# A change to a kernel

A Trainium2 kernel in raw Bass for eight cores. Each change is traced through the code before it is run; then its result is given, and at the end why.

## The inputs

From the reference program:

~~~python
kernel_name = 'mk_seq_postln_d1_jaxref_1024_ce3937'
def setup_inputs(seed: int = 0):
    np.random.seed(seed)
    _w = jnp.asarray
    def _L0_attn_setup():
        import jax, jax.numpy as jnp
        import numpy as np
        HEADS = 16
        NUM_CHUNKS = 8
        key = jax.random.key(seed)
        ks = jax.random.split(key, 6)
        B, T, C = (4, 4096, 1024)
        s = 1.0 / np.sqrt(C)
        x = jax.random.normal(ks[0], (B, T, C), jnp.float32)
        Wqkv = jax.random.normal(ks[1], (3 * C, C), jnp.float32) * s
        Wout = jax.random.normal(ks[2], (C, C), jnp.float32) * s
        bout = jnp.zeros((C,), jnp.float32)
        Wl1 = jax.random.normal(ks[3], (64, 1), jnp.float32)
        bl1 = jnp.zeros((64,), jnp.float32)
        Wl2 = jax.random.normal(ks[4], (HEADS, 64), jnp.float32) * 0.125
        bl2 = jnp.zeros((HEADS,), jnp.float32)
        return dict(x=x, Wqkv=Wqkv, Wout=Wout, bout=bout, Wl1=Wl1, bl1=bl1, Wl2=Wl2, bl2=bl2)
    _L0_attn_in = _L0_attn_setup()
    def _L0_ffn_setup():
        import jax, jax.numpy as jnp
        import numpy as np
        E = 8
        key = jax.random.key(seed)
        k0, k1, k2, k3 = jax.random.split(key, 4)
        B, S, H, F = (4, 4096, 1024, 4096)
        x = jax.random.normal(k0, (B, S, H), jnp.float32)
        Wr = jax.random.normal(k1, (E, H), jnp.float32) * 0.02
        W1 = jax.random.normal(k2, (E, H, F), jnp.float32) * 0.02
        b1 = jnp.zeros((E, F), jnp.float32)
        W2 = jax.random.normal(k3, (E, F, H), jnp.float32) * 0.02
        b2 = jnp.zeros((E, H), jnp.float32)
        return {'x': x, 'Wr': Wr, 'W1': W1, 'b1': b1, 'W2': W2, 'b2': b2}
    _L0_ffn_in = _L0_ffn_setup()
    _d = {
        "L0_attn_x": _L0_attn_in["x"],
        "L0_attn_Wqkv": _L0_attn_in["Wqkv"],
        "L0_attn_Wout": _L0_attn_in["Wout"],
        "L0_attn_bout": _L0_attn_in["bout"],
        "L0_attn_Wl1": _L0_attn_in["Wl1"],
        "L0_attn_bl1": _L0_attn_in["bl1"],
        "L0_attn_Wl2": _L0_attn_in["Wl2"],
        "L0_attn_bl2": _L0_attn_in["bl2"],
        "L0_ffn_Wr": _L0_ffn_in["Wr"],
        "L0_ffn_W1": _L0_ffn_in["W1"],
        "L0_ffn_b1": _L0_ffn_in["b1"],
        "L0_ffn_W2": _L0_ffn_in["W2"],
        "L0_ffn_b2": _L0_ffn_in["b2"],
    }
    _x0 = _d["L0_attn_x"]
    _d["L0_attn_x"] = jax.random.normal(jax.random.fold_in(jax.random.key(seed), 1), (8, 2048, 1024), dtype=_x0.dtype)
    del _x0
    return _d
~~~

## The kernel

This version passes the check below. Parts that the changes do not touch are left out, as marked.

~~~python
import numpy as np
import ml_dtypes
import concourse.bass as bass
import concourse.mybir as mybir
from concourse.bass_utils import run_bass_kernel_spmd
F32 = mybir.dt.float32
BF16 = mybir.dt.bfloat16
I32 = mybir.dt.int32
AF = mybir.ActivationFunctionType
ALU = mybir.AluOpType
AX = mybir.AxisListType
T = 2048
C = 1024
H = 16
FF = 4096
NE = 8
EPS = 1e-5
MAGIC = 0x5F1FFFF9
K1 = 0.703952253
K2 = 2.38924456
NP = 32
NU = 64
NT = 16
HS = 68
SEM_NAMES = (
    "cst", "lc", "c_id", "bout_in", "b2_in", "pos", "iota", "logpos", "h1", "small",
    "lam_mm", "lam", "lam0", "lsplit", "c_sel", "warm", "x0c", "l0_mm", "l0_out", "v1_mm", "v1_out", "ln_set",
    "tr_mm", "tr_out", "b6_mm", "b6_out", "b7_mm", "b7_out", "sc_mm", "av_mm", "av_out",
    "mx", "ex", "rc", "psc", "xb", "bn", "mv", "lnv", "rs", "nw", "nrm", "nrmb",
    "h_mm", "gelu", "y_mm", "z2", "rt_mm", "rt_sb", "rtt_mm", "rsm", "rex", "p7", "nmr",
    "x1t0", "x1t1", "x1id", "xb2", "bn2", "mv2", "lnv2", "rs2", "nrm2",
) + tuple(f"wq{j}" for j in range(8)) + tuple(f"wk{j}" for j in range(8)) \
  + tuple(f"wv{n}" for n in range(4)) + tuple(f"wo{n}" for n in range(4)) \
  + tuple(f"xt{b}{n}" for b in range(2) for n in range(4)) \
  + tuple(f"xs{n}" for n in range(2)) \
  + tuple(f"xr_in{i}" for i in range(6)) + tuple(f"z_st{i}" for i in range(6)) \
  + tuple(f"w1img{i}" for i in range(4)) + tuple(f"w2img{i}" for i in range(8)) \
  + tuple(f"w1_in{i}" for i in range(4)) + tuple(f"w2_in{i}" for i in range(8)) \
  + tuple(f"x1_in{i}" for i in range(2)) + tuple(f"out{i}" for i in range(4))
WO_HS = [21 + 2 * w for w in range(16)] + [53, 57, 59, 61, 63, 64, 65, 66]
WO_BY_HS = {i: w for w, i in enumerate(WO_HS)}
LN1_HS = [WO_HS[2 * t + 1] + 1 for t in range(12)]
LN1_BY_HS = {i: t for t, i in enumerate(LN1_HS)}
Z1_STEP = {(i + 1) // 2: t for t, i in enumerate(LN1_HS[:11])}
X1_DMA = 9
X1_STEP = {(i + 1) // 2 + 1: t for t, i in enumerate(LN1_HS[:X1_DMA])}
X1_BY_HS = {66: 9, 67: 10}
SLOT = [(t + 2) % 6 for t in range(NT)]
TURN = [SLOT[:t].count(SLOT[t]) for t in range(NT)]
def x_chunk_at(i):
    s, r = divmod(i - 2, 16)
    return (s + 1, r // 2) if 1 <= s <= 2 and r in (0, 2, 4, 6) else None
TR_USERS = []
B6_USERS = []
B7_USERS = []
for i in range(HS):
    g, odd = divmod(i, 2)
    if i >= 4:
        TR_USERS.append(("t", i - 4))
    if not odd:
        if g < NP:
            B6_USERS.append(("q", g))
            B7_USERS += [("l", g), ("k", g)] if g else [("k", g)]
    else:
        if g == 0:
            B6_USERS.append(("v", 0))
        if 0 < g < NP - 1:
            B6_USERS.append(("v", g + 1))
    if i in WO_BY_HS:
        B7_USERS.append(("wo", WO_BY_HS[i]))
    if i in X1_BY_HS:
        TR_USERS.append(("x1", X1_BY_HS[i]))
B7_USERS += [("wo", w) for w in range(24, 32)]
TR_USERS += [("x1", t) for t in range(11, 16)]
TR_AT = {b: n + 1 for n, b in enumerate(TR_USERS)}
B6_AT = {b: n + 1 for n, b in enumerate(B6_USERS)}
B7_AT = {b: n + 1 for n, b in enumerate(B7_USERS)}
def build_nc():
    nc = bass.Bass("TRN2", target_bir_lowering=False, dynamic_dma_scratch_size=16384)
    x_d = nc.dram_tensor("x", [T, C], F32, kind="ExternalInput")
    xt_d = nc.dram_tensor("xt", [4, 128, 4096], F32, kind="ExternalInput")
    wqk_d = nc.dram_tensor("wqk", [16, 128, 1024], F32, kind="ExternalInput")
    wv_d = nc.dram_tensor("wv", [4, 128, 2048], F32, kind="ExternalInput")
    wo_d = nc.dram_tensor("wo", [4, 128, 2048], F32, kind="ExternalInput")
    bout_d = nc.dram_tensor("bout", [C], F32, kind="ExternalInput")
    cst_d = nc.dram_tensor("cst", [128, 160], F32, kind="ExternalInput")
    lc_d = nc.dram_tensor("lc", [128, 88], F32, kind="ExternalInput")
    w1_d = nc.dram_tensor("w1", [C, FF], F32, kind="ExternalInput")
    w2_d = nc.dram_tensor("w2", [FF, C], F32, kind="ExternalInput")
    b2_d = nc.dram_tensor("b2", [C], F32, kind="ExternalInput")
    out_d = nc.dram_tensor("out", [T, C], F32, kind="ExternalOutput")
    w1img_d = nc.dram_tensor("w1img", [128, 32768], BF16, kind="Internal")
    w2img_d = nc.dram_tensor("w2img", [128, 32768], BF16, kind="Internal")
    z1_d = nc.dram_tensor("z1d", [T, C], F32, kind="Internal")
# ... lines 95 to 100 left out
    A = nc.alloc_sbuf_tensor
# ... lines 102 to 141 left out
    x1bf = at("x1bf", [128, 2048], BF16, offset=a_w2 + 28672)
    woT = at("woT", [128, 8192], BF16, offset=a_w2 + 32768)
    aoT = at("aoT", [128, 8192], BF16, offset=a_w2 + 49152)
    xring = at("xring", [128, 4096], F32, offset=a_w1f)
# ... lines 146 to 152 left out
    sc_ps = nc.alloc_psum_tensor("sc_ps", [128, 2048], F32)
    tr_ps = nc.alloc_psum_tensor("tr_ps", [128, 1024], BF16)
    av_ps = nc.alloc_psum_tensor("av_ps", [128, 512], F32)
    b6_ps = nc.alloc_psum_tensor("b6_ps", [128, 512], F32)
    b7_ps = nc.alloc_psum_tensor("b7_ps", [128, 512], F32)
    y_ps = (tr_ps[:, :].bitcast(F32), av_ps[:, :], b6_ps[:, :], b7_ps[:, :])
    sem = {s: nc.alloc_semaphore(name=s) for s in SEM_NAMES}
    def ap(t, row, np_, p0, c0, *dims):
        return bass.AP(t, p0 * row + c0, [[row, np_], *[list(d) for d in dims]])
    def xa(t, jh=None):
        buf, o = (xring, SLOT[t] * 1024) if SLOT[t] < 4 else (xres, (SLOT[t] - 4) * 1024)
        if jh is None:
            return buf[:, o:o + 1024]
        return buf[:, o + jh * 512:o + jh * 512 + 512]
    def xf(t, jh=None):
        o = (t % 2) * 1024
        if jh is None:
            return xres[:, o:o + 1024]
        return xres[:, o + jh * 512:o + jh * 512 + 512]
    def rows(d, t):
        return bass.AP(d, t * 128 * 1024, [[1024, 128], [1, 1024]])
    W1_PLACE = (2, 0, 1)
    def w1_at(f, cc):
        fb, f8 = divmod(f, 8)
        if fb == 3:
            return w1f[:, cc * 1024 + f8 * 128:cc * 1024 + f8 * 128 + 128]
        o = W1_PLACE[fb] * 8192 + cc * 1024 + f8 * 128
        return w1r[:, o:o + 128]
    W2_PLACE = (0, 1, 2, 4, 5, 6, 7, 3)
    def w2_at(f, jh):
        o = W2_PLACE[f // 4] * 4096 + (f % 4) * 1024 + jh * 512
        return w2sb[:, o:o + 512]
    def sync_program(e):
# ... lines 186 to 190 left out
        for step in range(36):
            if step == 31:
                e.wait_ge(sem["b6_mm"], B6_AT[("v", 31)])
                w1_load(e, 0)
            if step == 5:
                e.wait_ge(sem["x0c"], 2)
            if 5 <= step < 11:
                e.wait_ge(sem["b7_out"], B7_AT[("k", step)])
                if step == 7:
                    e.dma_start(bbc[:, :], bass.AP(bout_d, 0, [[0, 128], [1, 1024]])).then_inc(sem["bout_in"], 16)
# ... lines 201 to 207 left out
            if step == 31:
                e.wait_ge(sem["b7_mm"], B7_AT[("k", 31)])
                w1_load(e, 1)
                w1_load(e, 2)
# ... lines 212 to 218 left out
        z1_store(e, 14)
        e.wait_ge(sem["b7_mm"], B7_AT[("wo", 31)])
        for n in range(3, 7):
            w2_load(e, n)
        z1_store(e, 15)
        e.wait_ge(sem["xb"], 16)
        e.dma_start(bbc[:, :], bass.AP(b2_d, 0, [[0, 128], [1, 1024]])).then_inc(sem["b2_in"], 16)
        e.wait_ge(sem["tr_mm"], TR_AT[("x1", 15)])
        w2_load(e, 7)
        for t in range(2):
# ... lines 229 to 239 left out
                e.dma_start(xf(t), rows(z1_d, t + 2)).then_inc(sem[f"x1_in{t % 2}"], 16)
        for n in range(4):
            e.wait_ge(sem[f"out{n}"], 128)
        e.nop()
    def xs_load(e, n):
        e.dma_start(xring[:, n * 1024:n * 1024 + 1024],
                    bass.AP(xt_d, n * 1024, [[4096, 128], [1, 1024]])).then_inc(sem[f"xs{n}"], 16)
    def x1_dma(e, t):
        s, tt = divmod(t, 4)
        e.wait_ge(sem["nrm"], t + 1)
        e.dma_start_transpose(ap(x1T, 16384, 128, 0, s * 4096 + tt * 128, (512, 8), (1, 128)),
                              x1bf[:, (t % 2) * 1024:(t % 2) * 1024 + 1024]).then_inc(sem[f"x1t{t % 2}"], 16)
    def w1_load(e, fb):
        e.wait_ge(sem[f"w1img{fb}"], 128)
        e.dma_start(w1r[:, W1_PLACE[fb] * 8192:W1_PLACE[fb] * 8192 + 8192],
                    bass.AP(w1img_d, fb * 8192, [[32768, 128], [1, 8192]])).then_inc(sem[f"w1_in{fb}"], 16)
    def z1_store(e, t):
        e.wait_ge(sem["b7_out"], B7_AT[("wo", 2 * t + 1)])
        e.dma_start(rows(z1_d, t), xa(t)).then_inc(sem[f"z_st{SLOT[t]}"], 16)
    def xa_load(e, t):
        if t >= 6:
            e.wait_ge(sem["nrm"], t - 5)
            e.wait_ge(sem[f"z_st{SLOT[t]}"], 16 * TURN[t])
        e.dma_start(xa(t), rows(x_d, t)).then_inc(sem[f"xr_in{SLOT[t]}"], 16)
    def w2_load(e, n):
        e.wait_ge(sem[f"w2img{n}"], 64)
        e.dma_start(w2sb[:, W2_PLACE[n] * 4096:W2_PLACE[n] * 4096 + 4096],
                    bass.AP(w2img_d, n * 4096, [[32768, 128], [1, 4096]])).then_inc(sem[f"w2_in{n}"], 16)
    def xt_load(e, s, n):
        o = (s % 2) * 4096 + n * 1024
        e.dma_start(xT[:, o:o + 1024], bass.AP(xt_d, s * 128 * 4096 + n * 1024, [[4096, 128], [1, 1024]])).then_inc(
            sem[f"xt{s % 2}{n}"], 16)
    def wq_load(e, j):
        e.dma_start(wqkvT[:, j * 1024:j * 1024 + 1024], bass.AP(wqk_d, j * 128 * 1024, [[1024, 128], [1, 1024]])).then_inc(
            sem[f"wq{j}"], 16)
    def wk_load(e, j):
        e.dma_start(wqkvT[:, (8 + j) * 1024:(8 + j) * 1024 + 1024],
                    bass.AP(wqk_d, (8 + j) * 128 * 1024, [[1024, 128], [1, 1024]])).then_inc(sem[f"wk{j}"], 16)
    def wv_load(e, n):
        e.dma_start(wqkvT[:, 16384 + n * 2048:16384 + n * 2048 + 2048],
                    bass.AP(wv_d, n * 128 * 2048, [[2048, 128], [1, 2048]])).then_inc(sem[f"wv{n}"], 16)
    def wo_load(e, n):
        e.dma_start(woT[:, n * 2048:n * 2048 + 2048],
                    bass.AP(wo_d, n * 128 * 2048, [[2048, 128], [1, 2048]])).then_inc(sem[f"wo{n}"], 16)
    def gpsimd_program(e):
        wq_load(e, 0)
# ... lines 286 to 297 left out
        wv_load(e, 2)
        wv_load(e, 3)
        for j in range(4, 8):
            wq_load(e, j)
            wk_load(e, j)
        for n in range(4):
            xt_load(e, 1, n)
        for n in range(4):
            wo_load(e, n)
        for i in range(HS):
            g, odd = divmod(i, 2)
            u = i - 2
            if x_chunk_at(i) is not None:
                s, n = x_chunk_at(i)
                if n == 0:
                    e.wait_ge(sem["b6_mm"], B6_AT[("q", 8 * (s - 2) + 7)])
                    e.wait_ge(sem["b7_mm"], B7_AT[("k", 8 * (s - 2) + 7)])
                xt_load(e, s, n)
            if i in LN1_BY_HS:
                nmr_1(e, LN1_BY_HS[i])
            if 14 <= i < 66:
                image_dma(e, i - 14)
            if 0 <= u < NU:
                e.wait_ge(sem["rc"], u + 1)
                for j in range(4):
                    q = pex[:, (u % 4) * 1024 + j * 256:(u % 4) * 1024 + j * 256 + 256]
                    k = e.tensor_scalar(q, q, rr[:, (u % 2) * 4 + j:(u % 2) * 4 + j + 1], 1.0, ALU.mult, ALU.mult)
                k.then_inc(sem["psc"], 1)
            if i >= 17 and i % 4 == 1:
                add_bout(e, (i - 17) // 4)
        for t in range(13, 16):
            add_bout(e, t)
        e.wait_ge(sem["b7_out"], B7_AT[("k", 31)])
        e.wait_ge(sem["tr_mm"], TR_AT[("t", 63)])
        e.wait_ge(sem["av_mm"], 32)
        for f in range(12):
            e.dma_start(w2sb[:, f * 1024:f * 1024 + 1024],
                        bass.AP(w2_d, f * 128 * C, [[C, 128], [1, 1024]])).then_inc(sem[f"w2_in{f // 4}"], 16)
        for t in range(12, 16):
            nmr_1(e, t)
    def nmr_1(e, t):
        if t < 12:
            e.wait_ge(sem["rs"], t + 1)
        else:
            e.wait_ge(sem["nw"], 9 * (t - 11))
        e.tensor_scalar(nmr[:, t:t + 1], mv[:, 2 * t:2 * t + 1], rstd[:, t:t + 1], -1.0, ALU.mult, ALU.mult).then_inc(sem["nmr"], 1)
    def image_dma(e, n):
        if n < 32:
            fb, cc = divmod(n, 8)
            e.dma_start(bass.AP(w1img_d, fb * 8192 + cc * 1024, [[32768, 128], [1, 1024]]),
                        bass.AP(w1_d, cc * 128 * FF + fb * 1024, [[FF, 128], [1, 1024]])).then_inc(sem[f"w1img{fb}"], 16)
        else:
            f = n - 20
            e.dma_start(bass.AP(w2img_d, f * 1024, [[32768, 128], [1, 1024]]),
                        bass.AP(w2_d, f * 128 * C, [[C, 128], [1, 1024]])).then_inc(sem[f"w2img{f // 4}"], 16)
    def add_bout(e, t):
        if t == 0:
            e.wait_ge(sem["bout_in"], 16)
        e.wait_ge(sem[f"xr_in{SLOT[t]}"], 16 * (TURN[t] + 1))
        e.tensor_tensor(xa(t), xa(t), bbc[:, :], ALU.add).then_inc(sem["xb"], 1)
    def tensor_program(e):
        def mm(out, lhsT, rhs, start, stop):
            return e.matmul(out, lhsT, rhs, start=start, stop=stop, skip_group_check=True)
        def tr_bank(unit):
            if TR_AT[unit] > 1:
                e.wait_ge(sem["tr_out"], TR_AT[unit] - 1)
        def b6_bank(unit):
            if B6_AT[unit] > 1:
                e.wait_ge(sem["b6_out"], B6_AT[unit] - 1)
        def b7_bank(unit):
            if B7_AT[unit] > 1:
                e.wait_ge(sem["b7_out"], B7_AT[unit] - 1)
        def eight(dst, src):
            for cc in range(8):
                i = e.transpose(dst[:, cc * 128:cc * 128 + 128], src(cc), identbf[:, :])
            return i
        def x1_transpose(t):
            tr_bank(("x1", t))
            if t < 12:
                e.wait_ge(sem["nrm"], t + 1)
            else:
                e.wait_ge(sem["nrmb"], t - 11)
            o = (t % 2) * 1024
            eight(tr_ps, lambda cc: x1bf[:, o + cc * 128:o + cc * 128 + 128]).then_inc(sem["tr_mm"], 1)
        def xt_ready(s, n):
            e.wait_ge(sem[f"xt{s % 2}{n}"], 16 * (s // 2 + (1 if s % 2 or n >= 2 else 0)))
        def xT_at(s, cc, c0, n):
            o = (s % 2) * 4096 + cc * 512 + c0
            return xT[:, o:o + n]
        def q_unit(g):
            s, p = divmod(g, 8)
            b6_bank(("q", g))
            if s == 0:
                e.wait_ge(sem[f"wq{p}"], 16)
            for cc in range(8):
                if s and p == 0 and cc % 2 == 0:
                    xt_ready(s, cc // 2)
                i = mm(b6_ps[:, :], wqkvT[:, p * 1024 + cc * 128:p * 1024 + cc * 128 + 128], xT_at(s, cc, 0, 512), cc == 0, cc == 7)
            i.then_inc(sem["b6_mm"], 1)
        def zeros(n):
            for _ in range(n):
                mm(av_ps[:, :], pex[:, 512:640], pex[:, 0:512], True, True)
        def first_qk():
            def q(*ccs):
                for cc in ccs:
                    i = mm(b6_ps[:, :], wqkvT[:, cc * 128:cc * 128 + 128], xT_at(0, cc, 0, 512), cc == 0, cc == 7)
                return i
            def k(*ccs):
                for cc in ccs:
                    i = mm(b7_ps[:, :], wqkvT[:, 8192 + cc * 128:8192 + cc * 128 + 128], xT_at(0, cc, 0, 512), cc == 0, cc == 7)
                return i
            e.wait_ge(sem["warm"], 1)
# ... lines 410 to 425 left out
            xt_ready(0, 3)
            q(6, 7).then_inc(sem["b6_mm"], 1)
            k(6, 7).then_inc(sem["b7_mm"], 1)
            e.wait_ge(sem["c_sel"], 16)
            e.wait_ge(sem["lsplit"], 5)
            mm(av_ps[:, :], sel[:, 0:128], lamq[:, 0:512], True, True).then_inc(sem["l0_mm"], 1)
        def k_unit(g):
            s, p = divmod(g, 8)
            b7_bank(("k", g))
            if s == 0:
                e.wait_ge(sem[f"wk{p}"], 16)
            for cc in range(8):
                o = (8 + p) * 1024 + cc * 128
                i = mm(b7_ps[:, :], wqkvT[:, o:o + 128], xT_at(s, cc, 0, 512), cc == 0, cc == 7)
            i.then_inc(sem["b7_mm"], 1)
        def v_unit(m):
            s, r = divmod(m, 8)
            hv, tt = divmod(r, 4)
            if m != 1:
                b6_bank(("v", m))
            if m < 4:
                bank = y_ps[0] if m == 1 else b6_ps
                a, half = divmod(m, 2)
                e.wait_ge(sem[f"wv{a}"], 16)
                for t2 in range(2):
                    for cc in range(8):
                        o = 16384 + a * 2048 + cc * 256
                        i = mm(bank[:, t2 * 256:t2 * 256 + 256], xT_at(0, cc, (2 * half + t2) * 128, 128),
                               wqkvT[:, o:o + 256], cc == 0, cc == 7)
            else:
                for cc in range(8):
                    if s and r == 0 and cc % 2 == 0:
                        xt_ready(s, cc // 2)
                    if m == 4 and cc % 4 == 0:
                        e.wait_ge(sem[f"wv{2 + cc // 4}"], 16)
                    wv = ap(wqkvT, 24576, 128, 0, 16384 + cc * 256, (2048, 2), (1, 256)) if hv == 0 else \
                        wqkvT[:, 20480 + cc * 512:20480 + cc * 512 + 512]
                    i = mm(b6_ps[:, :], xT_at(s, cc, tt * 128, 128), wv, cc == 0, cc == 7)
            i.then_inc(sem["v1_mm" if m == 1 else "b6_mm"], 1)
        def wo_unit(w):
            s, r = divmod(w, 8)
            tt, jh = divmod(r, 2)
            b7_bank(("wo", w))
            if r == 0:
                e.wait_ge(sem["av_out"], 8 * s + 8)
            for cc in range(8):
                if w < 2 and cc % 4 == 0:
                    e.wait_ge(sem[f"wo{2 * jh + cc // 4}"], 16)
                o = (s % 2) * 4096 + cc * 512 + tt * 128
                i = mm(b7_ps[:, :], aoT[:, o:o + 128], woT[:, jh * 4096 + cc * 512:jh * 4096 + cc * 512 + 512], cc == 0, cc == 7)
            i.then_inc(sem["b7_mm"], 1)
        def score_pair(g):
            e.wait_ge(sem["b6_out"], B6_AT[("q", g)])
            e.wait_ge(sem["b7_out"], B7_AT[("k", g)])
            if g:
                e.wait_ge(sem["ex"], 2 * g)
            else:
                e.wait_ge(sem["lam"], 4)
            for c in range(2):
                o = (g % 4) * 512 + c * 256
                for qb in range(2):
                    for hh in range(2):
                        i = mm(sc_ps[:, c * 1024 + hh * 512 + qb * 256:c * 1024 + hh * 512 + qb * 256 + 256],
                               ap(qT, 2048, 64, 64 * hh, o + qb * 128, (1, 128)),
                               ap(kT, 2048, 64, 64 * hh, o, (1, 256)), True, True)
                i.then_inc(sem["sc_mm"], 1)
        def p_transpose(u):
            tr_bank(("t", u))
            e.wait_ge(sem["psc"], u + 1)
            if u == 0:
                e.wait_ge(sem["v1_out"], 1)
                e.wait_ge(sem["c_id"], 16)
            for hh in range(2):
                for kb in range(2):
                    for qb in range(2):
                        o = (u % 4) * 1024 + (hh * 2 + qb) * 256 + kb * 128
                        d = (hh * 2 + kb) * 256 + qb * 128
                        i = e.transpose(tr_ps[:, d:d + 128], pex[:, o:o + 128], identbf[:, :])
            i.then_inc(sem["tr_mm"], 1)
        def av_pair(g):
            n = g // 4
            e.wait_ge(sem["tr_out"], TR_AT[("t", 2 * g + 1)])
            if g:
                e.wait_ge(sem["av_out"], g)
            e.wait_ge(sem["b6_out"], B6_AT[("v", 4 * n + 3 if n else 3 * (g // 2))])
            for c in range(2):
                for kb in range(2):
                    for hh in range(2):
                        o = (n % 2) * 2048 + (2 * c + kb) * 512 + (g % 4) * 128 + hh * 64
                        i = mm(ap(av_ps, 512, 64, 64 * hh, c * 256, (1, 256)), vtok[:, o:o + 64],
                               pts[:, c * 1024 + (hh * 2 + kb) * 256:c * 1024 + (hh * 2 + kb) * 256 + 256],
                               kb == 0, kb == 1)
            i.then_inc(sem["av_mm"], 1)
        def h_unit(gi, f):
            n = 32 * gi + f
            if n < 4:
                e.wait_ge(sem["ex"], 63 + n // 2)
            else:
                e.wait_ge(sem["gelu"], n - 3)
            if gi == 0 and f % 8 == 0:
                e.wait_ge(sem[f"w1_in{f // 8}"], 16)
            if f == 0:
                if gi == 0:
                    e.wait_ge(sem["x1t0"], 16 * ((X1_DMA + 1) // 2))
                    e.wait_ge(sem["x1t1"], 16 * (X1_DMA // 2))
                if gi >= 2:
                    e.wait_ge(sem["tr_out"], TR_AT[("x1", 4 * gi + 3)])
            for cc in range(8):
                o = gi * 4096 + cc * 512
                i = mm(sc_ps[:, (n % 4) * 512:(n % 4) * 512 + 512], w1_at(f, cc), x1T[:, o:o + 512], cc == 0, cc == 7)
            i.then_inc(sem["h_mm"], 1)
        def y_unit(gi, tt, jh):
# ... lines 538 to 542 left out
            for f in range(32):
                if n < 2 and f % 4 == 0:
                    e.wait_ge(sem[f"w2_in{f // 4}"], 64 if f < 12 else 16)
                if tt == 0 and jh == 0:
                    e.wait_ge(sem["gelu"], 32 * gi + f + 1)
                i = mm(y_ps[n % 4], hT[:, f * 512 + tt * 128:f * 512 + tt * 128 + 128], w2_at(f, jh), f == 0, f == 31)
                if n == 0 and f == 15:
                    router_back()
            i.then_inc(sem["y_mm"], 1)
        def router_scores():
            e.wait_ge(sem["tr_out"], TR_AT[("x1", 15)])
            e.wait_ge(sem["b7_out"], B7_AT[("wo", 31)])
            e.wait_ge(sem["small"], 1)
            for cc in range(8):
                for s in range(4):
                    i = mm(ap(b7_ps, 512, 8, 32 * s, 0, (1, 512)), wrT[:, cc * 8:cc * 8 + 8],
                           x1T[:, s * 4096 + cc * 512:s * 4096 + cc * 512 + 512], cc == 0, cc == 7)
            i.then_inc(sem["rt_mm"], 1)
        def router_back():
            e.wait_ge(sem["rt_sb"], 1)
            e.wait_ge(sem["cst"], 16)
            for tt in range(4):
                i = e.transpose(b6_ps[:, tt * 128:tt * 128 + 128], lsc[:, tt * 128:tt * 128 + 128], identf)
            i.then_inc(sem["rtt_mm"], 1)
        def lam_unit(s):
            e.wait_ge(sem["h1"], s + 1)
            i = mm(ap(sc_ps, 2048, 16, 0, s * 512, (1, 512)), lc[0:64, 0:16], h1[:, s * 512:s * 512 + 512], True, True)
            i.then_inc(sem["lam_mm"], 1)
        def lam_rows(g):
            s, p = divmod(g, 8)
            b7_bank(("l", g))
            if p == 0:
                e.wait_ge(sem["lsplit"], 5 * s + 5)
            mm(b7_ps[:, :], sel[:, p * 128:p * 128 + 128], lamq[:, s * 512:s * 512 + 512], True, True).then_inc(sem["b7_mm"], 1)
        first_qk()
        for i in range(HS):
            g, odd = divmod(i, 2)
            u = i - 2
            if i == 64:
                p_transpose(u - 2)
            if 0 <= u < NU and not odd:
                score_pair(u // 2)
            first = odd and i not in WO_BY_HS and i - 1 not in X1_BY_HS
            if first and 0 <= u - 2 < NU:
                p_transpose(u - 2)
            if not odd and 0 < g < NP:
                lam_rows(g)
            if not odd and 0 < g < NP:
                q_unit(g)
            if odd:
                if g == 0:
                    v_unit(0)
                if g + 1 < NP:
                    v_unit(g + 1)
            if i == 66:
                wo_unit(WO_BY_HS[i])
            if not first and 0 <= u - 2 < NU and i != 64:
                p_transpose(u - 2)
            if not odd and 0 < g < NP:
                k_unit(g)
            if i in WO_BY_HS and i != 66:
                wo_unit(WO_BY_HS[i])
            if i == 67:
                h_unit(0, 1)
            if 0 <= u - 2 < NU and (u - 2) % 2:
                av_pair((u - 2) // 2)
            if i in X1_BY_HS:
                x1_transpose(X1_BY_HS[i])
            if i == 66:
                h_unit(0, 0)
            if i == 67:
                h_unit(0, 2)
                h_unit(0, 3)
        for f in range(4, 32):
            h_unit(0, f)
            if f < 20 and f % 2:
                wo_unit(24 + (f - 4) // 2)
            if f in (6, 12, 16, 20, 23):
                x1_transpose({6: 11, 12: 12, 16: 13, 20: 14, 23: 15}[f])
            if f == 29:
                router_scores()
        for gi in range(4):
            if gi:
                for f in range(32):
                    h_unit(gi, f)
            for tt in range(4):
                for jh in range(2):
                    y_unit(gi, tt, jh)
    def scalar_program(e):
        xs_load(e, 1)
        e.wait_ge(sem["pos"], 1)
        e.activation(lnt[:, 2:3], posb[:, 4:5], AF.Ln).then_inc(sem["ln_set"], 1)
# ... lines 635 to 655 left out
        for i in range(HS):
            g, odd = divmod(i, 2)
            u = i - 2
            if i in LN1_BY_HS and i != 65:
                rstd_rows(e, LN1_BY_HS[i])
            if not odd and 0 < g < NP:
                lam_out(e, g)
            if 0 <= u < NU:
                e.wait_ge(sem["mx"], u + 1)
                if u >= 4:
                    e.wait_ge(sem["tr_mm"], TR_AT[("t", u - 4)])
# ... lines 667 to 669 left out
                exp_part(e, u, 1)
            if odd and 0 <= u < NU:
                exp_part(e, u, 2)
                exp_part(e, u, 3).then_inc(sem["ex"], 1)
            if not odd and 0 < g < NP:
                q_out(e, g)
            if odd:
                if g == 0:
                    v_out(e, 0)
                if g + 1 < NP:
                    v_out(e, g + 1)
            if not odd and 0 <= u < NU:
                exp_part(e, u, 2)
                exp_part(e, u, 3).then_inc(sem["ex"], 1)
            if 0 <= u - 2 < NU and (u - 2) % 2:
                av_out(e, (u - 2) // 2)
            if i == 65:
# ... lines 687 to 706 left out
    def rstd_rows(e, t):
        e.wait_ge(sem["mv"], t + 1)
        e.activation(lnt[:, 2:3], mv[:, 2 * t + 1:2 * t + 2], AF.Ln, bias=posb[:, 4:5], scale=1.0).then_inc(sem["lnv"], 1)
        e.wait_ge(sem["lnv"], t + 1)
        e.activation(rstd[:, t:t + 1], lnt[:, 2:3], AF.Exp, scale=-0.5).then_inc(sem["rs"], 1)
    def ln1_act(e, t):
        e.wait_ge(sem["nmr"], t + 1)
        if 2 <= t < X1_DMA + 2:
            e.wait_ge(sem[f"x1t{t % 2}"], 16 * (t // 2))
        elif t >= 2:
            e.wait_ge(sem["tr_mm"], TR_AT[("x1", t - 2)])
        e.activation(x1bf[:, (t % 2) * 1024:(t % 2) * 1024 + 1024], xa(t), AF.Identity, bias=nmr[:, t:t + 1],
                     scale=rstd[:, t:t + 1]).then_inc(sem["nrm"], 1)
    def rstd_out(e, t):
        e.wait_ge(sem["mv2"], t + 1)
        e.activation(lnt[:, 2:3], mv2[:, (t % 2) * 2 + 1:(t % 2) * 2 + 2], AF.Ln, bias=posb[:, 4:5], scale=1.0).then_inc(sem["lnv2"], 1)
        e.wait_ge(sem["lnv2"], t - 11)
        e.activation(rs2[:, t % 2:t % 2 + 1], lnt[:, 2:3], AF.Exp, scale=-0.5).then_inc(sem["rs2"], 1)
    def gelu(e, n):
        gi, f = divmod(n, 32)
        e.wait_ge(sem["h_mm"], n + 1)
        if gi and f == 0:
            e.wait_ge(sem["y_mm"], 8 * gi)
        if n == 0:
            e.wait_ge(sem["sc_mm"], 64)
            e.wait_ge(sem["cst"], 16)
        if n == 24:
            e.wait_ge(sem["av_mm"], 32)
        e.activation(hT[:, f * 512:f * 512 + 512], sc_ps[:, (n % 4) * 512:(n % 4) * 512 + 512], AF.Gelu,
                     bias=cst[:, f:f + 1], scale=1.0).then_inc(sem["gelu"], 1)
    def exp_part(e, u, j):
        b = (u % 2) * 4 + j
        return e.activation(pex[:, (u % 4) * 1024 + j * 256:(u % 4) * 1024 + j * 256 + 256],
                            sc_ps[:, (u % 2) * 1024 + j * 256:(u % 2) * 1024 + j * 256 + 256], AF.Exp,
                            bias=nm[:, b:b + 1], scale=1.0, accum_out=sm[:, b:b + 1])
    def lam_out(e, g):
        e.wait_ge(sem["b7_mm"], B7_AT[("l", g)])
        if g >= 2:
            e.wait_ge(sem["b7_out"], B7_AT[("k", g - 2)])
        e.copy(lams[:, (g % 2) * 512:(g % 2) * 512 + 512], b7_ps[:, :]).then_inc(sem["b7_out"], 1)
    def q_out(e, g):
        e.wait_ge(sem["b6_mm"], B6_AT[("q", g)])
        if g >= 4:
            e.wait_ge(sem["sc_mm"], 2 * (g - 4) + 2)
        e.mul(qT[:, (g % 4) * 512:(g % 4) * 512 + 512], b6_ps[:, :], 0.125).then_inc(sem["b6_out"], 1)
    def v_out(e, m):
        n, tt = divmod(m, 4)
        if m == 1:
            e.wait_ge(sem["v1_mm"], 1)
        else:
            e.wait_ge(sem["b6_mm"], B6_AT[("v", m)])
        if n >= 2 and tt == 0:
            e.wait_ge(sem["av_mm"], 4 * (n - 2) + 4)
        if m < 4:
            a, half = divmod(m, 2)
            e.copy(ap(vtok, 4096, 128, 0, half * 1024 + a * 256, (512, 2), (1, 256)),
                   (y_ps[0] if m == 1 else b6_ps[:, :]).rearrange("p (a b) -> p a b", a=2)).then_inc(
                sem["v1_out" if m == 1 else "b6_out"], 1)
        else:
            o = (n % 2) * 2048 + tt * 512
            e.copy(vtok[:, o:o + 512], b6_ps[:, :]).then_inc(sem["b6_out"], 1)
    def av_out(e, g):
        s, p = divmod(g, 8)
        e.wait_ge(sem["av_mm"], g + 1)
        if s >= 2 and p == 0:
            e.wait_ge(sem["b7_mm"], B7_AT[("wo", 8 * (s - 2) + 7)])
        o = (s % 2) * 4096 + p * 512
        e.copy(aoT[:, o:o + 512], av_ps[:, :]).then_inc(sem["av_out"], 1)
    def x1_rows(e, t):
        e.wait_ge(sem[f"x1_in{t % 2}"], 16 * (t // 2 + 1))
        e.activation(xf(t), xf(t), AF.Identity, bias=nmr[:, t:t + 1], scale=rstd[:, t:t + 1]).then_inc(sem["x1id"], 1)
    def vector_program(e):
# ... lines 779 to 781 left out
        e.memset(posb[:, 4:5], EPS).then_inc(sem["pos"], 1)
        e.memset(lamq[:, :], 0.0).then_inc(sem["lam0"], 1)
        for n in range(2):
            e.wait_ge(sem[f"xs{n}"], 16)
            e.tensor_copy(xT[:, n * 1024:n * 1024 + 1024], xring[:, n * 1024:n * 1024 + 1024]).then_inc(sem["x0c"], 1)
        e.wait_ge(sem["lam0"], 1)
        lam_split(e, 0)
        e.wait_ge(sem["lc"], 16)
        e.tensor_copy(wrT[:, :], lc[:, 24:88]).then_inc(sem["small"], 1)
        e.memset(lsc[:, :], 0.0).then_inc(sem["lam0"], 1)
        for i in range(HS):
            g, odd = divmod(i, 2)
            u = i - 2
            if i == 64:
                pt_out(e, u - 2)
            if 0 <= u < NU and not odd:
                row_max(e, u)
                row_max(e, u + 1)
            if 0 <= u - 2 < NU and i != 64:
                pt_out(e, u - 2)
            if not odd:
                if g < NP:
                    k_out(e, g)
            elif g < 3:
                lam_split(e, g + 1)
            if i in WO_BY_HS:
                z1_half(e, WO_BY_HS[i])
            if 0 <= u < NU:
                e.wait_ge(sem["ex"], u + 1)
                if u >= 2:
                    e.wait_ge(sem["psc"], u - 1)
                e.reciprocal(rr[:, (u % 2) * 4:(u % 2) * 4 + 4], sm[:, (u % 2) * 4:(u % 2) * 4 + 4]).then_inc(sem["rc"], 1)
            if i in WO_BY_HS:
                z1_stats(e, WO_BY_HS[i])
            if i in X1_BY_HS:
                x1_out(e, X1_BY_HS[i])
        for w in range(24, 32):
            z1_half(e, w)
            z1_stats(e, w)
            if w == 24:
                x1_out(e, 11)
            if w % 2:
                ln1_rows(e, w // 2)
            if w % 2 and w > 25:
                x1_out(e, w // 2 - 1)
        x1_out(e, 15)
        router_out(e)
        for t in range(NT):
            ln2_tile(e, t)
    def pt_out(e, v):
        e.wait_ge(sem["tr_mm"], TR_AT[("t", v)])
        if v >= 2:
            e.wait_ge(sem["av_mm"], v // 2)
        e.tensor_copy(pts[:, (v % 2) * 1024:(v % 2) * 1024 + 1024], tr_ps[:, :]).then_inc(sem["tr_out"], 1)
    def row_max(e, u):
        e.wait_ge(sem["sc_mm"], u + 1)
        e.tensor_reduce(nm[:, (u % 2) * 4:(u % 2) * 4 + 4],
                        ap(sc_ps, 2048, 128, 0, (u % 2) * 1024, (256, 4), (1, 256)),
                        AX.X, ALU.max, negate=True).then_inc(sem["mx"], 1)
    def eight_of(t):
        return t[:, :].rearrange("p (a b) -> p a b", a=8)
    def lam_split(e, s):
        o = s * 512
        row, mid = lamrow[:, o:o + 512], lmid[:, o:o + 512]
        hi, mid_q, lo_q = (lamq[32 * n:32 * n + 16, o:o + 512] for n in range(3))
        e.wait_ge(sem["lam"], s + 1)
        e.tensor_copy(hi, row).then_inc(sem["lsplit"], 1)
        e.wait_ge(sem["lsplit"], 5 * s + 1)
        e.tensor_tensor(row, row, hi, ALU.subtract).then_inc(sem["lsplit"], 1)
        e.wait_ge(sem["lsplit"], 5 * s + 2)
        e.tensor_copy(mid, row).then_inc(sem["lsplit"], 1)
        e.tensor_copy(mid_q, row).then_inc(sem["lsplit"], 1)
        e.wait_ge(sem["lsplit"], 5 * s + 3)
        e.tensor_tensor(lo_q, row, mid, ALU.subtract).then_inc(sem["lsplit"], 1)
    def k_out(e, g):
        e.wait_ge(sem["b7_mm"], B7_AT[("k", g)])
        if g:
            e.wait_ge(sem["b7_out"], B7_AT[("l", g)])
        else:
            e.wait_ge(sem["l0_out"], 1)
        if g >= 4:
            e.wait_ge(sem["sc_mm"], 2 * (g - 4) + 2)
        e.tensor_tensor(kT[:, (g % 4) * 512:(g % 4) * 512 + 512], b7_ps[:, :], lams[:, (g % 2) * 512:(g % 2) * 512 + 512],
                        ALU.mult).then_inc(sem["b7_out"], 1)
    def z1_half(e, w):
        t, jh = divmod(w, 2)
        e.wait_ge(sem["b7_mm"], B7_AT[("wo", w)])
        e.wait_ge(sem["xb"], t + 1)
        e.tensor_tensor(xa(t, jh), b7_ps[:, :], xa(t, jh), ALU.add).then_inc(sem["b7_out"], 1)
    def z1_stats(e, w):
        t, jh = divmod(w, 2)
        e.wait_ge(sem["b7_out"], B7_AT[("wo", w)])
        if t:
            e.wait_ge(sem["mv"], t)
        e.bn_stats(bns[:, jh * 6:jh * 6 + 6], xa(t, jh)).then_inc(sem["bn"], 1)
        if jh:
            e.wait_ge(sem["bn"], w + 1)
            e.bn_aggr(mv[:, 2 * t:2 * t + 2], bns[:, 0:12]).then_inc(sem["mv"], 1)
    def rsqrt(e, n0, var, y):
        v, t = lnt[:, 0:1], lnt[:, 1:2]
        e.tensor_scalar(v, var, EPS, None, ALU.add).then_inc(sem["nw"], 1)
        e.wait_ge(sem["nw"], n0 + 1)
        e.tensor_scalar(t.bitcast(I32), v.bitcast(I32), 1, None, ALU.logical_shift_right).then_inc(sem["nw"], 1)
        e.wait_ge(sem["nw"], n0 + 2)
        e.tensor_scalar(y.bitcast(I32), t.bitcast(I32), -1.0, float(MAGIC), ALU.mult, ALU.add).then_inc(sem["nw"], 1)
        for r, (a, b) in enumerate(((-K1, K1 * K2), (-0.5, 1.5))):
            e.wait_ge(sem["nw"], n0 + 3 * r + 3)
            e.scalar_tensor_tensor(t, v, y, y, ALU.mult, ALU.mult).then_inc(sem["nw"], 1)
            e.wait_ge(sem["nw"], n0 + 3 * r + 4)
            e.tensor_scalar(t, t, a, b, ALU.mult, ALU.add).then_inc(sem["nw"], 1)
            e.wait_ge(sem["nw"], n0 + 3 * r + 5)
            e.tensor_tensor(y, y, t, ALU.mult).then_inc(sem["nw"], 1)
    def ln1_rows(e, t):
        e.wait_ge(sem["mv"], t + 1)
        rsqrt(e, 9 * (t - 12), mv[:, 2 * t + 1:2 * t + 2], rstd[:, t:t + 1])
        e.wait_ge(sem["nw"], 9 * (t - 12) + 9)
        e.wait_ge(sem["tr_mm"], TR_AT[("x1", t - 2)])
        e.tensor_scalar(x1bf[:, (t % 2) * 1024:(t % 2) * 1024 + 1024], xa(t), mv[:, 2 * t:2 * t + 1], rstd[:, t:t + 1],
                        ALU.subtract, ALU.mult).then_inc(sem["nrmb"], 1)
    def x1_out(e, t):
        s, tt = divmod(t, 4)
        e.wait_ge(sem["tr_mm"], TR_AT[("x1", t)])
        e.tensor_copy(ap(x1T, 16384, 128, 0, s * 4096 + tt * 128, (512, 8), (1, 128)), eight_of(tr_ps)).then_inc(sem["tr_out"], 1)
    def router_out(e):
        e.wait_ge(sem["rt_mm"], 1)
        e.tensor_copy(lsc[:, :], b7_ps[:, :]).then_inc(sem["rt_sb"], 1)
        e.wait_ge(sem["rtt_mm"], 1)
        logits = ap(b6_ps, 512, 128, 0, 0, (128, 4), (32, 4), (1, 8))
        m, s, r = rst[:, 0:16], rst[:, 16:32], rst[:, 32:48]
        ex = lsc[:, 0:128].rearrange("p (a b c) -> p a b c", a=4, b=4)
# ... lines 912 to 914 left out
        e.wait_ge(sem["rex"], 1)
        e.tensor_reduce(s, ex, AX.X, ALU.add).then_inc(sem["rsm"], 1)
        e.wait_ge(sem["rsm"], 3)
        e.reciprocal(r, s).then_inc(sem["rsm"], 1)
        e.wait_ge(sem["rsm"], 4)
        e.tensor_tensor(p7[:, :], r, ap(lsc, 512, 128, 0, 7, (8, 16)), ALU.mult).then_inc(sem["p7"], 1)
    def ln2_tile(e, t):
# ... lines 922 to 926 left out
        e.wait_ge(sem["x1id"], t + 1)
        e.scalar_tensor_tensor(xf(t), bbc[:, :], p, xf(t), ALU.mult, ALU.add).then_inc(sem["xb2"], 1)
        e.wait_ge(sem["xb2"], t + 1)
        for jh in range(2):
            e.wait_ge(sem["y_mm"], 2 * t + jh + 1)
            e.scalar_tensor_tensor(xf(t, jh), y_ps[(2 * t + jh) % 4], p, xf(t, jh), ALU.mult, ALU.add).then_inc(sem["z2"], 1)
            e.wait_ge(sem["z2"], 2 * t + jh + 1)
            if t:
# ... lines 935 to 946 left out
        for jh in range(2):
# ... lines 948 to 951 left out
        def _(eng):
            tensor_program(eng)
        @block.vector
        def _(eng):
            vector_program(eng)
        @block.scalar
        def _(eng):
            scalar_program(eng)
        @block.gpsimd
        def _(eng):
            gpsimd_program(eng)
        @block.sync
        def _(eng):
            sync_program(eng)
    return nc
_NC_CACHE = None
# ... lines 968 to 1006 left out
~~~

## The check

Each version is built for the chip and then run in the instruction-level simulator with its race detector on. The run must end, and the outputs must be finite and agree with the reference within bounds. A version can fail by a data race, a semaphore race, a deadlock, NaN or inf, wrong values, a read of memory that it has not written, or a refusal by the build. The simulator fills memory that was never written with NaN and refuses most reads of bytes that still belong to an earlier tile.

## Change 1, to the kernel above

~~~diff
--- before.py
+++ after.py
@@ -39,12 +39,12 @@
   + tuple(f"x1_in{i}" for i in range(2)) + tuple(f"out{i}" for i in range(4))
 WO_HS = [21 + 2 * w for w in range(16)] + [53, 57, 59, 61, 63, 64, 65, 66]
 WO_BY_HS = {i: w for w, i in enumerate(WO_HS)}
+WO_IN_B6 = (20, 22)
 LN1_HS = [WO_HS[2 * t + 1] + 1 for t in range(12)]
 LN1_BY_HS = {i: t for t, i in enumerate(LN1_HS)}
 Z1_STEP = {(i + 1) // 2: t for t, i in enumerate(LN1_HS[:11])}
 X1_DMA = 9
 X1_STEP = {(i + 1) // 2 + 1: t for t, i in enumerate(LN1_HS[:X1_DMA])}
-X1_BY_HS = {66: 9, 67: 10}
 SLOT = [(t + 2) % 6 for t in range(NT)]
 TURN = [SLOT[:t].count(SLOT[t]) for t in range(NT)]
 def x_chunk_at(i):
@@ -67,11 +67,9 @@
         if 0 < g < NP - 1:
             B6_USERS.append(("v", g + 1))
     if i in WO_BY_HS:
-        B7_USERS.append(("wo", WO_BY_HS[i]))
-    if i in X1_BY_HS:
-        TR_USERS.append(("x1", X1_BY_HS[i]))
+        (B6_USERS if WO_BY_HS[i] in WO_IN_B6 else B7_USERS).append(("wo", WO_BY_HS[i]))
 B7_USERS += [("wo", w) for w in range(24, 32)]
-TR_USERS += [("x1", t) for t in range(11, 16)]
+TR_USERS += [("x1", t) for t in range(9, 16)]
 TR_AT = {b: n + 1 for n, b in enumerate(TR_USERS)}
 B6_AT = {b: n + 1 for n, b in enumerate(B6_USERS)}
 B7_AT = {b: n + 1 for n, b in enumerate(B7_USERS)}
@@ -255,6 +253,8 @@
                     bass.AP(w1img_d, fb * 8192, [[32768, 128], [1, 8192]])).then_inc(sem[f"w1_in{fb}"], 16)
     def z1_store(e, t):
         e.wait_ge(sem["b7_out"], B7_AT[("wo", 2 * t + 1)])
+        if 2 * t in WO_IN_B6:
+            e.wait_ge(sem["b6_out"], B6_AT[("wo", 2 * t)])
         e.dma_start(rows(z1_d, t), xa(t)).then_inc(sem[f"z_st{SLOT[t]}"], 16)
     def xa_load(e, t):
         if t >= 6:
@@ -313,9 +313,9 @@
                     e.wait_ge(sem["b6_mm"], B6_AT[("q", 8 * (s - 2) + 7)])
                     e.wait_ge(sem["b7_mm"], B7_AT[("k", 8 * (s - 2) + 7)])
                 xt_load(e, s, n)
-            if i in LN1_BY_HS:
+            if i in LN1_BY_HS and i < 65:
                 nmr_1(e, LN1_BY_HS[i])
-            if 14 <= i < 66:
+            if 14 <= i < 65:
                 image_dma(e, i - 14)
             if 0 <= u < NU:
                 e.wait_ge(sem["rc"], u + 1)
@@ -323,6 +323,10 @@
                     q = pex[:, (u % 4) * 1024 + j * 256:(u % 4) * 1024 + j * 256 + 256]
                     k = e.tensor_scalar(q, q, rr[:, (u % 2) * 4 + j:(u % 2) * 4 + j + 1], 1.0, ALU.mult, ALU.mult)
                 k.then_inc(sem["psc"], 1)
+            if i == 65:
+                image_dma(e, i - 14)
+            if i in LN1_BY_HS and i >= 65:
+                nmr_1(e, LN1_BY_HS[i])
             if i >= 17 and i % 4 == 1:
                 add_bout(e, (i - 17) // 4)
         for t in range(13, 16):
@@ -465,15 +469,19 @@
         def wo_unit(w):
             s, r = divmod(w, 8)
             tt, jh = divmod(r, 2)
-            b7_bank(("wo", w))
+            if w in WO_IN_B6:
+                b6_bank(("wo", w))
+            else:
+                b7_bank(("wo", w))
             if r == 0:
                 e.wait_ge(sem["av_out"], 8 * s + 8)
             for cc in range(8):
                 if w < 2 and cc % 4 == 0:
                     e.wait_ge(sem[f"wo{2 * jh + cc // 4}"], 16)
                 o = (s % 2) * 4096 + cc * 512 + tt * 128
-                i = mm(b7_ps[:, :], aoT[:, o:o + 128], woT[:, jh * 4096 + cc * 512:jh * 4096 + cc * 512 + 512], cc == 0, cc == 7)
-            i.then_inc(sem["b7_mm"], 1)
+                i = mm((b6_ps if w in WO_IN_B6 else b7_ps)[:, :], aoT[:, o:o + 128],
+                       woT[:, jh * 4096 + cc * 512:jh * 4096 + cc * 512 + 512], cc == 0, cc == 7)
+            i.then_inc(sem["b6_mm" if w in WO_IN_B6 else "b7_mm"], 1)
         def score_pair(g):
             e.wait_ge(sem["b6_out"], B6_AT[("q", g)])
             e.wait_ge(sem["b7_out"], B7_AT[("k", g)])
@@ -582,7 +590,7 @@
                 p_transpose(u - 2)
             if 0 <= u < NU and not odd:
                 score_pair(u // 2)
-            first = odd and i not in WO_BY_HS and i - 1 not in X1_BY_HS
+            first = odd and i not in WO_BY_HS
             if first and 0 <= u - 2 < NU:
                 p_transpose(u - 2)
             if not odd and 0 < g < NP:
@@ -594,25 +602,30 @@
                     v_unit(0)
                 if g + 1 < NP:
                     v_unit(g + 1)
-            if i == 66:
-                wo_unit(WO_BY_HS[i])
-            if not first and 0 <= u - 2 < NU and i != 64:
+            if not first and 0 <= u - 2 < NU and i < 64:
                 p_transpose(u - 2)
             if not odd and 0 < g < NP:
                 k_unit(g)
-            if i in WO_BY_HS and i != 66:
+            if i in WO_BY_HS and i < 65:
                 wo_unit(WO_BY_HS[i])
-            if i == 67:
-                h_unit(0, 1)
-            if 0 <= u - 2 < NU and (u - 2) % 2:
+            if 0 <= u - 2 < NU and (u - 2) % 2 and i < 65:
                 av_pair((u - 2) // 2)
-            if i in X1_BY_HS:
-                x1_transpose(X1_BY_HS[i])
+            if i == 65:
+                p_transpose(61)
+                wo_unit(22)
+                av_pair(30)
             if i == 66:
+                wo_unit(23)
+                p_transpose(62)
                 h_unit(0, 0)
             if i == 67:
+                p_transpose(63)
+                h_unit(0, 1)
+                av_pair(31)
                 h_unit(0, 2)
+                x1_transpose(9)
                 h_unit(0, 3)
+                x1_transpose(10)
         for f in range(4, 32):
             h_unit(0, f)
             if f < 20 and f % 2:
@@ -797,24 +810,28 @@
             if 0 <= u < NU and not odd:
                 row_max(e, u)
                 row_max(e, u + 1)
-            if 0 <= u - 2 < NU and i != 64:
+            if i == 64:
+                pt_out(e, u - 1)
+            if 0 <= u - 2 < NU and i not in (64, 65):
                 pt_out(e, u - 2)
             if not odd:
                 if g < NP:
                     k_out(e, g)
             elif g < 3:
                 lam_split(e, g + 1)
-            if i in WO_BY_HS:
+            if i in WO_BY_HS and i != 65:
                 z1_half(e, WO_BY_HS[i])
             if 0 <= u < NU:
                 e.wait_ge(sem["ex"], u + 1)
                 if u >= 2:
                     e.wait_ge(sem["psc"], u - 1)
                 e.reciprocal(rr[:, (u % 2) * 4:(u % 2) * 4 + 4], sm[:, (u % 2) * 4:(u % 2) * 4 + 4]).then_inc(sem["rc"], 1)
+            if i == 65:
+                z1_half(e, WO_BY_HS[i])
             if i in WO_BY_HS:
                 z1_stats(e, WO_BY_HS[i])
-            if i in X1_BY_HS:
-                x1_out(e, X1_BY_HS[i])
+        x1_out(e, 9)
+        x1_out(e, 10)
         for w in range(24, 32):
             z1_half(e, w)
             z1_stats(e, w)
@@ -865,12 +882,19 @@
                         ALU.mult).then_inc(sem["b7_out"], 1)
     def z1_half(e, w):
         t, jh = divmod(w, 2)
-        e.wait_ge(sem["b7_mm"], B7_AT[("wo", w)])
         e.wait_ge(sem["xb"], t + 1)
-        e.tensor_tensor(xa(t, jh), b7_ps[:, :], xa(t, jh), ALU.add).then_inc(sem["b7_out"], 1)
+        if w in WO_IN_B6:
+            e.wait_ge(sem["b6_mm"], B6_AT[("wo", w)])
+            e.tensor_tensor(xa(t, jh), b6_ps[:, :], xa(t, jh), ALU.add).then_inc(sem["b6_out"], 1)
+        else:
+            e.wait_ge(sem["b7_mm"], B7_AT[("wo", w)])
+            e.tensor_tensor(xa(t, jh), b7_ps[:, :], xa(t, jh), ALU.add).then_inc(sem["b7_out"], 1)
     def z1_stats(e, w):
         t, jh = divmod(w, 2)
-        e.wait_ge(sem["b7_out"], B7_AT[("wo", w)])
+        if w in WO_IN_B6:
+            e.wait_ge(sem["b6_out"], B6_AT[("wo", w)])
+        else:
+            e.wait_ge(sem["b7_out"], B7_AT[("wo", w)])
         if t:
             e.wait_ge(sem["mv"], t)
         e.bn_stats(bns[:, jh * 6:jh * 6 + 6], xa(t, jh)).then_inc(sem["bn"], 1)
~~~

### Trace

1. The hunks, in order.
- `WO_IN_B6 = (20, 22)` is new. `X1_BY_HS` goes.
- User lists: `("wo", 20)` and `("wo", 22)` move from `B7_USERS` to `B6_USERS`. x1 units 9 and 10 follow `("t", 63)` in `TR_USERS`.
- `z1_store`: an extra wait on `b6_out` for t = 10 and 11.
- GpSimd: at i = 65 `image_dma` and `nmr_1` move behind the `psc` scaling.
- `wo_unit`: units 20 and 22 use `b6_ps`, `b6_bank` and `b6_mm`.
- Tensor loop: `first` loses its third term, and i = 65, 66, 67 are written out by hand.
- Vector loop: `pt_out(61)` moves to i = 64, `z1_half(22)` goes behind the reciprocal, and `x1_out(9)` and `x1_out(10)` go after the loop.
- `z1_half`, `z1_stats`: `b6_ps`, `b6_mm` and `b6_out` for 20 and 22.

2. Does the b6 list match tensor issue order? `WO_HS` ends 53, 57, 59, 61, 63, 64, 65, 66 for w = 16 to 23. The list holds 32 q entries and 31 v entries (v0, v2 to v31), so its tail is v31 (i = 61), q31 (i = 62, place 63), wo20 (i = 63, place 64), wo22 (i = 65, place 65). On TensorE, `q_unit(31)` at 62, `wo_unit(20)` at 63 and `wo_unit(22)` at 65 come in that order. Unit 20 waits for `b6_out` 63, and unit 22 for 64, which `z1_half(20)` supplies. `b6_out` now has a ScalarE and a VectorE incrementer, but each increment needs its own `b6_mm` count and the next unit needs the previous `b6_out`, so the chain fixes their order.

3. Does b7 stay consistent? Its tail is l31, k31 (i = 62), wo21 (64), wo23 (66), wo24 and on. `wo_unit(21)` waits for k31's count and `wo_unit(23)` for wo21's. That matches the issue order.

4. Is `z1_store` still ordered behind both halves? For t = 10 it waits for `b7_out` at wo21 and `b6_out` at wo20, and for t = 11 at wo23 and wo22. Both halves are covered.

5. Can `router_back` overwrite `b6_ps` while `z1_half(22)` reads it? `z1_stats(22)` waits on VectorE for `b6_out` at wo22, and `rt_sb` is raised by a later VectorE instruction. `router_back` opens with `e.wait_ge(sem["rt_sb"], 1)`, which closes it.

6. Could the moved `pt_out(61)` at i = 64 deadlock? It sits before `z1_half(21)` on VectorE. It needs `tr_mm` at t61, from `p_transpose(61)` at tensor i = 65. That one needs `tr_out` 61 (from `pt_out(60)`, earlier in VectorE's i = 64) and `psc` 62, which GpSimd gives at i = 63. Before it, `wo_unit(21)` needs only k31's `b7_out`, long past. No cycle. `wo_unit(22)` then needs `z1_half(20)`, from i = 63.

7. GpSimd at i = 65: `psc` 64 comes from `rc` 64, which follows `ex` 64. Nothing in that chain needs `nmr_1(10)`. The ScalarE lines around `i == 65` are left out.

8. Now the tensor loop's transposes, iteration by iteration.
- i = 63: u − 2 = 59, 63 is in `WO_BY_HS`, so `first` is false; the `i < 64` branch gives `p_transpose(59)` once.
- i = 64: the top branch gives `p_transpose(60)`; `first` is false because i is even, and `i < 64` is false. Once.
- i = 65: 65 is in `WO_BY_HS`, `first` is false, `i < 64` is false; the hand-written block gives `p_transpose(61)`. Once.
- i = 66: even, so `first` is false; the block gives `p_transpose(62)`. Once.
- i = 67: `HS = 68`, so this trip exists. u = 65 and u − 2 = 63, below `NU = 64`. `first = odd and i not in WO_BY_HS` with 67 absent from `WO_BY_HS` is true.

9. Does i = 67 therefore issue unit 63 twice? `if first and 0 <= u - 2 < NU: p_transpose(u - 2)` issues `p_transpose(63)`. No later condition of the trip stops the block `if i == 67: p_transpose(63)`. The removed term `i - 1 not in X1_BY_HS` made `first` false at 67, because 66 was a key. With that term gone, two copies are issued, with no unit between them: `g + 1 < NP` is false at g = 33, and `av_pair` has `i < 65`.

10. Does any wait in the second copy hold it until VectorE has read the first? `TR_AT[("t", 63)]` is 64: 64 t units, then x1 9 at 65. `tr_bank` waits for `tr_out` 63 in both copies, and `psc` 64 is the same too. So the second copy starts with no wait left. The first copy ends with `tr_mm` = 64. On VectorE, `pt_out(63)` waits for `tr_mm` 64 and then runs `e.tensor_copy(pts[...], tr_ps[:, :])`. The second copy's eight transposes write all of `tr_ps`, the same PSUM bank, and nothing orders them with that read. The first copy's `tr_mm` increment orders only the first write before the read. Writing equal values does not order the accesses. The Trainium skill's PSUM page says that a TensorE write and a VectorE read of one bank × quadrant at once raise `PSUM_COLLISION`, and that software has to guard the bank with semaphores.

11. What follows it? The second copy raises `tr_mm` to 65, the count that `x1_out(9)` waits for (`TR_AT[("x1", 9)]` = 65). That lets `x1_out(9)` start before `x1_transpose(9)` has written, and later x1 copies are one count early. `x1_transpose(9)` itself waits for `tr_out` 64, so it can write `tr_ps` while `x1_out(9)` reads: another unordered pair, and wrong x1T data besides. All `tr_mm` increments come from TensorE, so the count is off by one rather than met by rival incrementers. No wait lacks an increment because of it; surplus counts only release waits sooner.

12. Remaining places. `h_unit(0, 0)` to `h_unit(0, 3)` wait on `ex` 63 and 64 before writing sc_ps, and need no gelu. x1 units 9 and 10 wait for `nrm` 10 and 11 from ScalarE, where the order of `ln1_act` is left out. VectorE's new operand `b6_ps` is its one PSUM input, beside `xa` in SBUF, which is legal.

13. Weighing: the bank move to b6 holds up in its counts and waits. The duplicate `p_transpose(63)` at i = 67 is present on every schedule, and its write of `tr_ps` is unordered with `pt_out(63)`. The off-by-one in `tr_mm` and the wrong values come after it. The forecast is a data race on `tr_ps`, between the second transpose of unit 63 on TensorE and VectorE's copy of it.

Verdict before the run: it fails with a data race (chance of passing: 3 in 100).

### Result

The version failed with a data race.

~~~text
PsumBankConflict: PSUM bank conflict (core 0): DVE READ(tr_ps) and the earlier PE WRITE(tr_ps) both use PSUM bank 4, partitions 0-31, and nothing orders them: the earlier instruction is PE instruction #2084 and engine DVE is only synchronized with PE instructions through #2076.
Prior Instruction I-2687 :  PE Matmult out=[dt.bfloat16@tr_ps_set+896:[[1024, 128], [1, 128]]] in=[dt.bfloat16@identbf_set:[[128, 128], [1, 128]], dt.bfloat16@pex_48_set+3968:[[4096, 128], [1, 128]]] start_tensor_calc=True stop_tensor_calc=True is_transpose=True tile_size=(128, 128) tile_position=(0, 0)  update:S[tr_mm]++1
Current Instruction I-6078 : DVE TensorCopy out=[dt.bfloat16@pts_49_set+1024:[[2048, 128], [1, 1024]]] in=[dt.bfloat16@tr_ps_set:[[1024, 128], [1, 1024]]]  update:S[tr_out]++1
~~~

## Trying a fix

Steps 9 and 10 found it. PE #2084 is the last of the second `p_transpose(63)`'s eight transposes; #2076 ends the first, which `pt_out(63)` waits for. Offsets `pex`+3968, `tr_ps`+896 and `pts`+1024 fit unit 63. One copy must go; no other unit is issued twice.

~~~diff
--- before.py
+++ after.py
@@ -620,5 +620,4 @@
                 h_unit(0, 0)
             if i == 67:
-                p_transpose(63)
                 h_unit(0, 1)
                 av_pair(31)
~~~

The `first` branch still issues unit 63 once, at the same place before `h_unit(0, 1)`. `tr_mm` is then 64 after it and 65 only after `x1_transpose(9)`, so `pt_out(63)` and `x1_out(9)` read finished data and each next write waits for `tr_out`. No wait loses its increment. The remaining risk is a hidden fault around ScalarE's left-out lines at `i == 65`; the printed bank, `nrm` and `psc` chains show no cycle. Chance of passing: 90 in 100.

The patched version passed the check.

The pass confirms that one `p_transpose(63)` is enough and that no other fault shows in the simulator; the patched version was not run on a chip. The patch cures the fault. It gives up no overlap and no part of the change, since the `first` branch issues the unit at the same place, and no second place needs mending. The forecast says that the left-out ScalarE lines were not checked.

## Why change 1 failed

A semaphore count orders only the work issued up to its increment, and the bank must be guarded by such a wait. This rests on the message and the Trainium skill's PSUM page. Before the change, the third term of `first` kept the early branch out of i = 67. The fault would matter on a chip too: by that page a colliding TensorE write and VectorE read raise an error, and the read mostly gets wrong data.

The trace in hindsight. The forecast before the run was right. Steps 9 and 10 decided it, and both hold: the trip i = 67 calls `p_transpose(63)` twice, and the count orders only the first copy. The off-by-one of step 11 is a second effect that the message does not name and that was not run separately; the patched version lacks it, since one call restores the count. The pass supports the bank move of steps 2 to 5 and the moved `pt_out(61)` of step 6 in the simulator. Steps 7 and 12 touched ScalarE lines that are left out, and said so.

To carry over. When a loop's late iterations are rewritten by hand and a term of a guard is dropped, evaluate every remaining guard at each of those iterations and check that each unit is issued once, since a surplus semaphore increment satisfies later waits early.
